# A change to a kernel

A Trainium2 kernel in Tile for eight cores. Each change is traced through the code before it is run; then its result is given, and at the end why.

## The inputs

From the reference program:

~~~python
kernel_name = 'mk_decoder_preln_d1_seqx_r4_8e9115'
~~~

The reference program's inputs, by name, type and shape, before any split over the cores:

~~~text
x: bfloat16 [2, 1024, 256]
ctx_1024: bfloat16 [2, 77, 256]
L0_attn_Wc_down: bfloat16 [256, 128]
L0_attn_Wq_up: bfloat16 [128, 256]
L0_attn_Wkv_up: bfloat16 [128, 32]
L0_attn_Wc_proj: bfloat16 [256, 256]
L0_xattn_W_qkv: bfloat16 [256, 768]
L0_xattn_b_qkv: bfloat16 [768]
L0_xattn_W_out: bfloat16 [256, 256]
L0_xattn_b_out: bfloat16 [256]
L0_ffn_gate_w: bfloat16 [14, 256]
L0_ffn_w1: bfloat16 [14, 256, 512]
L0_ffn_b1: bfloat16 [14, 512]
L0_ffn_w2: bfloat16 [14, 512, 256]
L0_ffn_b2: bfloat16 [14, 256]
~~~

## The kernel

This version passes the check below. Parts that the changes do not touch are left out, as marked.

~~~python
import numpy as np
import ml_dtypes
import concourse.bass as bass
from concourse import mybir
from concourse.dve_ops import TENSOR_ADD_SAT
BF = mybir.dt.bfloat16
F32 = mybir.dt.float32
U16 = mybir.dt.uint16
AF = mybir.ActivationFunctionType
OP = mybir.AluOpType
AX = mybir.AxisListType
I32 = mybir.dt.int32
F16 = mybir.dt.float16
ET = mybir.EngineType
BIG = 3.0e38
RZ_MIN, RZ_MAX = 1.0e-28, 1.0e28
class Plan:
    HOP = {"pe": 0.2, "act": 0.15, "dve": 0.14, "pool": 0.14, "ext": 0.0}
    def __init__(self, free, slots):
        self.ops, self.wr, self.rd = [], {}, {}
        self.free, self.slots, self.floor = dict(free), slots, 0.0
    def ext(self, key, t):
        self.add("ext", 0.0, None, (), (key,), at=t)
    def add(self, eng, dur, fn, r, w, b=0.0, at=0.0, slots=True, nb=0.0):
        o = dict(eng=eng, dur=dur, fn=fn, b=b, nb=nb, at=max(at, self.floor if eng != "ext" else 0.0), i=len(self.ops), pre={}, suc=[], ps=[])
        for k in list(r) + list(w):
# ... lines 27 to 110 left out
def input_shard_spec():
    return {"x": ("core_a", None, None), "ctx_1024": ("core_a", None, None)}
def kernel(tc, ins, outs):
    nc = tc.nc
    bf = ml_dtypes.bfloat16
    p = np.arange(128)
    mk = np.stack([np.where(p[:, None] <= 4 * np.arange(32)[None, :] + i, BIG, 0.0) for i in range(4)])
    cmask_d = nc.inline_tensor(mk.astype(bf), name="cmask_c")
    tk = np.stack([4 * p[:, None] + 512 * np.arange(2)[None, :] + i for i in range(4)])
    tok_d = nc.inline_tensor(tk.astype(np.float32), name="tok_c")
    x = ins["x"]
    ctx = ins["ctx_1024"]
    out = outs[0]
    with (
        tc.sbuf_pool(name="cst", bufs=1) as cst,
        tc.sbuf_pool(name="wk", bufs=2) as wk,
        tc.psum_pool(name="po", bufs=1) as po,
    ):
        def c(shape, dt, name):
            return cst.tile(shape, dt, name=name)
        SB_ = [po.tile([128, 1024], F32, name=f"S{i}") for i in range(2)]
        MB_ = [po.tile([128, 512], F32, name=f"M{i}") for i in range(2)]
        rot = {"s": 0, "m": 0}
        def smt():
            rot["s"] += 1
            return SB_[rot["s"] % 2]
        def misc():
            rot["m"] += 1
            return MB_[rot["m"] % 2]
        def w_(shape, dt, name):
            return wk.tile(shape, dt, name=name, tag=name)
        with tc.manual_schedule():
# ... lines 143 to 146 left out
            wkvu = c([128, 32], BF, "wkvu")
            ident = c([128, 128], BF, "ident")
            gm = c([128, 8, 256], BF, "gm")
            cmask = c([128, 32], BF, "cmask")
# ... lines 151 to 174 left out
            nc.vector.memset(eps[:], 1e-5)
            ones = c([128, 256], BF, "ones")
            nc.vector.memset(ones[:], 1.0)
            zer = c([128, 272], BF, "zer")
            nc.vector.memset(zer[:], 0.0)
            V = c([128, 8, 17], BF, "V")
            nc.gpsimd.memset(V[:, :, 16:17], 1.0)
            brow = c([128, 128], BF, "brow")
            nc.gpsimd.memset(brow[:], 0.0)
            gw = c([128, 256], BF, "gw")
            nc.gpsimd.memset(gw[:], 0.0)
            PT = {}
            for j in range(4):
                PT[0, j] = PT[1, 4 + j] = c([128, 16, 128], BF, f"PTd{j}")
            PT[1, 0] = PT[1, 2] = c([128, 16, 128], BF, "PTa")
            PT[1, 1] = PT[1, 3] = c([128, 16, 128], BF, "PTb")
            b2 = c([128, 256], BF, "b2")
            nc.gpsimd.memset(b2[:], 0.0)
            iota5 = c([128, 512], F16, "iota5")
            xg = c([128, 2, 768], BF, "xg")
            yT_ = c([128, 2, 768], BF, "yT_")
            xe = [c([128, 2, 256], BF, f"xe{i}") for i in range(4)]
            ye = [c([128, 2, 256], BF, f"ye{i}") for i in range(2)]
            hT = [c([128, 4, 256], BF, f"hT{i}") for i in range(2)]
            identf = c([128, 128], F32, "identf")
            tri = c([128, 128], BF, "tri")
            V2 = c([128, 16, 17], BF, "V2")
            wqkv = c([128, 2, 768], BF, "wqkv")
            ctxs = c([128, 256], BF, "ctxs")
            nc.sync.dma_start(out=ctxs[0:77, :], in_=ctx[0])
            nc.sync.dma_start(out=brow[0:56, :], in_=ins["L0_ffn_b1"].rearrange("e (c p) -> (e c) p", p=128))
            nc.sync.dma_start(out=brow[56:60, :], in_=bq[0:512].rearrange("(c p) -> c p", p=128))
            nc.sync.dma_start(out=gw[0:14, :], in_=ins["L0_ffn_gate_w"][:, :])
            nc.sync.dma_start(out=wqkv[:], in_=ins["L0_xattn_W_qkv"].rearrange("(k p) d -> p k d", p=128))
            wcp = c([128, 2, 256], BF, "wcp")
            nc.sync.dma_start(out=wcp[:], in_=ins["L0_attn_Wc_proj"].rearrange("(k p) d -> p k d", p=128))
            bvb = c([128, 256], BF, "bvb")
            nc.sync.dma_start(out=bvb[:], in_=bq[512:768].partition_broadcast(128))
            wout = c([128, 2, 256], BF, "wout")
            nc.sync.dma_start(out=wout[:], in_=ins["L0_xattn_W_out"].rearrange("(k p) d -> p k d", p=128))
            bob = c([128, 256], BF, "bob")
            nc.sync.dma_start(out=bob[:], in_=ins["L0_xattn_b_out"][:].partition_broadcast(128))
            nc.sync.dma_start(out=b2[0:14, :], in_=ins["L0_ffn_b2"][:, :])
            w1 = c([128, 14, 2, 512], BF, "w1")
            w2 = c([128, 14, 4, 256], BF, "w2")
            for e in range(0, 14, 2):
                nc.sync.dma_start(
                    out=w1[:, e:e + 2], in_=ins["L0_ffn_w1"][e:e + 2].rearrange("e (k p) f -> p e k f", p=128))
                nc.sync.dma_start(
                    out=w2[:, e:e + 2], in_=ins["L0_ffn_w2"][e:e + 2].rearrange("e (k p) d -> p e k d", p=128))
            xT = c([128, 2, 1024], BF, "xT")
            stx = c([128, 10, 6], F32, "stx")
# ... lines 227 to 231 left out
            KT = c([128, 8, 128], BF, "KT")
# ... lines 233 to 256 left out
            OH = c([128, 2, 2, 14], BF, "OH")
            GT = c([128, 2, 2, 14], BF, "GT")
# ... lines 259 to 261 left out
            O = [po.tile([128, 512], F32, name=f"O{t}") for t in range(2)]
            P = O[0][:, 384:440]
            pl = Plan({"act": 2.7, "pool": 2.6, "dve": 0.8, "pe": 0.4}, {"S:": 2, "M:": 2, "N:": 1})
            A = pl.add
            where = {}
            def bank(k):
                return {"S": SB_, "M": MB_, "N": O[1:]}[k[0]][where[k]]
            def bfv(k, n):
                return bank(k)[:].bitcast(BF)[:, 0:n * 128].rearrange("p (a b) -> p a b", b=128)
            def ev(eng, dst, src, r, w, n, b=0.0):
                if eng == "act":
                    A("act", n / 1200 + 0.051, lambda: nc.scalar.copy(dst, src()), r, w, b)
                else:
                    A("dve", n / 960 + 0.065, lambda: nc.vector.tensor_copy(dst, src()), r, w, b)
            def ix(i):
                return i if i < 2 else (i - 6 if i >= 8 else i + 2)
# ... lines 278 to 281 left out
            def f():
                for k in range(2):
                    nc.tensor.transpose(bfv("M:wt", 2)[:, k, :], wcd[:, k, :], ident[:])
# ... lines 285 to 289 left out
            def f():
                for k in range(2):
                    nc.tensor.matmul(bank("S:wq")[:, k * 512:k * 512 + 256], wcTc[:, k * 128:(k + 1) * 128], wqu[:], start=True, stop=True)
            A("pe", 0.43, f, ["wcTc", "wqu"], ["S:wq"])
            def f():
                for k in range(2):
                    nc.tensor.matmul(bank("S:wq")[:, 256 + k * 512:288 + k * 512], wcTc[:, k * 128:(k + 1) * 128], wkvu[:], start=True, stop=True)
# ... lines 297 to 300 left out
            def stats(i, key):
                src = xt[:, i, :] if i < 8 else xo[:, i - 8, :]
                A("dve", 0.335, lambda: nc.vector.bn_stats(stx[:, ix(i), :], src), [key], [f"st{i}"])
                A("dve", 0.075, lambda: nc.vector.bn_aggr(mvx[:, ix(i), :], stx[:, ix(i), :]), [f"st{i}"], [f"mv{i}"])
            def rstds(ids, b=0.0):
                lo, hi = min(map(ix, ids)), max(map(ix, ids)) + 1
                ks = [f"mv{i}" for i in ids]
                A("act", 0.19, lambda: nc.scalar.activation(lnx[:, lo:hi], mvx[:, lo:hi, 1], AF.Ln, bias=eps[:]), ks + ["eps"],
                  [f"ln{i}" for i in ids], b)
                A("act", 0.1, lambda: nc.scalar.activation(rsx[:, lo:hi], lnx[:, lo:hi], AF.Exp, scale=-0.5), [f"ln{i}" for i in ids],
                  [f"rs{i}" for i in ids], b)
            def ktrans(j0, n, xkey, eng, b=0.0, pk="M:"):
                for j in range(j0, j0 + n, 2):
                    def f(j=j):
                        for jj in range(2):
                            for k in range(2):
                                nc.tensor.transpose(bfv(f"{pk}x{j}", 4)[:, k * 2 + jj, :], xt[:, j + jj, k * 128:(k + 1) * 128], ident[:])
                    A("pe", 0.4 if j < 4 else 0.27, f, [xkey, "ident"], [f"{pk}x{j}"], b)
                    ev(eng, xT[:, :, j * 128:(j + 2) * 128], lambda j=j: bfv(f"{pk}x{j}", 4).rearrange("p (k a) b -> p k (a b)", k=2),
                       [f"{pk}x{j}"], [f"xT{j}"], 256 if eng == "dve" else 512, b)
            def kproj(j0, n, eng, b=0.0):
                def f():
                    for jj in range(n):
                        for k in range(2):
                            nc.tensor.matmul(bank(f"M:k{j0}")[:, jj * 32:jj * 32 + 32], xT[:, k, (j0 + jj) * 128:(j0 + jj + 1) * 128],
                                             wkv[:, k, :], start=(k == 0), stop=(k == 1))
# ... lines 327 to 341 left out
            def krept(j0, n, eng, b=0.0):
                def f():
                    for jj in range(n):
                        nc.tensor.transpose(bfv(f"M:t{j0}", n)[:, jj, :], Krep[:, j0 + jj].rearrange("p g d -> p (g d)"), ident[:])
                A("pe", 0.1 * n, f, [f"Kr{j}" for j in range(j0, j0 + n)] + ["ident"], [f"M:t{j0}"], b)
                ev(eng, KT[:, j0:j0 + n, :], lambda: bfv(f"M:t{j0}", n), [f"M:t{j0}"], [f"KT{j}" for j in range(j0, j0 + n)],
                   128 * n // (2 if eng == "dve" else 1), b)
            xoT = [c([128, 2, 128], BF, f"xoT{t}") for t in range(2)]
            qn = [c([128, 256], BF, f"qn{t}") for t in range(2)]
            qT = [c([128, 2, 128], BF, f"qT{t}") for t in range(2)]
            def tr2(key, src, r, dst, w, eng, b=0.0):
                def f():
                    for k in range(2):
                        nc.tensor.transpose(bfv(key, 2)[:, k, :], src[:, k * 128:(k + 1) * 128], ident[:])
                A("pe", 0.15, f, r + ["ident"], [key], b)
                ev(eng, dst, lambda: bfv(key, 2), [key], w, 128 if eng == "dve" else 256, b)
            def queries(t, e1, e2, e3, b=0.0):
                qk = "M:" if t == 0 else "N:"
                tr2(f"N:xo{t}", xo[:, t, :], ["xo"], xoT[t][:], [f"xoT{t}"], e1, b)
                def f():
                    for k in range(2):
                        nc.tensor.matmul(bank(f"{qk}q{t}")[:, 0:256], xoT[t][:, k, :], wqc[:, k, :], start=(k == 0), stop=(k == 1))
# ... lines 364 to 404 left out
            NK = ["N:xo0", "N:qt0", "N:xo1", "N:q1", "N:qt1"]
            def attn(t, bb):
                def A(eng, dur, fn, r, w, b=0.0, slots=True):
                    pl.add(eng, dur, fn, r, w, slots=slots, b=bb)
# ... lines 409 to 420 left out
                        def f(j=j, lo=lo, w=w, st=st, n=n, g0=g0, sk=sk):
                            Sv = bank(sk)[:, 0:n * st].rearrange("p (g s) -> p g s", g=n)[:, :, 0:2 * w]
                            for q in range(n):
                                nc.tensor.matmul(Sv[:, q, :], KT[:, j, :], qz[t][:, g0 + q, :, lo:128], start=True, stop=True)
                        A("pe", n * 2 * w / 1950 + 0.02, f, [f"KT{j}"] + [f"qz{t}.{g}" for g in range(g0, g0 + n, 2)], [sk])
                        def f(j=j, lo=lo, w=w, st=st, n=n, g0=g0, sk=sk):
                            Sv = bank(sk)[:, 0:n * st].rearrange("p (g s) -> p g s", g=n)[:, :, 0:2 * w]
                            dst = PT[t, j][:].rearrange("p (c g) w -> p g c w", c=2)[:, g0:g0 + n, :, lo:128]
                            nc.scalar.activation(dst, Sv.rearrange("p g (c w) -> p g c w", c=2), AF.Exp)
                        A("act", n * 2 * w / 1200 + 0.051, f, [sk], pk)
                        if d >= 0:
                            def f(j=j, lo=lo, n=n, g0=g0):
                                strip = PT[t, j][:].rearrange("p (c g) w -> p g c w", c=2)[:, g0:g0 + n, :, lo:lo + 32]
                                nc.vector.tensor_tensor(
                                    strip, strip, cmask[:].unsqueeze(1).unsqueeze(1).to_broadcast([128, n, 2, 32]), op=OP.min)
                            A("dve", n * 32 / 960 + 0.065, f, pk + ["cmask"], pk)
                        def f(j=j, n=n, g0=g0):
                            for g in range(g0, g0 + n):
                                for h in (g, 8 + g):
                                    nc.tensor.matmul(O[t][:, h * 17:(h + 1) * 17], PT[t, j][:, h, :], V[:, j, :],
                                                     start=False, stop=(j == 4 * t + 3), skip_group_check=True)
                        A("pe", n * 2 * 0.026, f, pk + [f"V{j}"] + ([f"Pz{d}"] if d > 0 else []) + [f"O{t}"], [f"O{t}"])
            def xprep(A):
                def f():
                    mb = bank("M:cx")[:].bitcast(BF)
                    nc.tensor.transpose(mb[:, 0:128], brow[:], ident[:])
                    for k in range(2):
                        nc.tensor.transpose(mb[:, 128 + k * 128:128 + k * 128 + 77], ctxs[0:77, k * 128:(k + 1) * 128],
                                            ident[0:77, 0:77])
# ... lines 450 to 453 left out
                def f():
                    for cc in range(2):
                        for k in range(2):
                            nc.tensor.matmul(bank("M:xk")[:, cc * 77:(cc + 1) * 77], wqkv[:, k, 256 + cc * 128:256 + (cc + 1) * 128],
                                             ctxT[:, k, :], start=(k == 0), stop=(k == 1))
# ... lines 459 to 466 left out
                def f():
                    for k in range(2):
                        nc.tensor.matmul(bank("M:xv")[0:77, 0:256], ctxT[:, k, :], wqkv[:, k, 512:768], start=(k == 0), stop=(k == 1))
# ... lines 470 to 478 left out
                def f():
                    for k in range(2):
                        nc.tensor.transpose(bank("M:gt")[:, k * 128:(k + 1) * 128], gwc[:, k * 128:(k + 1) * 128], identf[:])
# ... lines 482 to 484 left out
                def f():
                    for kk in range(2):
                        for cc in range(2):
                            nc.tensor.transpose(bfv("M:wo", 4)[:, 2 * cc + kk, :], wout[:, kk, cc * 128:(cc + 1) * 128], ident[:])
                A("pe", 0.3, f, ["wout", "ident"], ["M:wo"])
                A("dve", 0.33, lambda: nc.vector.tensor_copy(woT[:], bfv("M:wo", 4)), ["M:wo"], ["woT"])
                A("pool", 0.1, lambda: nc.gpsimd.tensor_copy(gTb[:, 0], gT[:]), ["gT"], ["gTh"])
                A("pool", 0.1, lambda: nc.gpsimd.tensor_tensor(gTb[:, 1], gT[:], gTb[:, 0], op=OP.subtract), ["gT", "gTh"], ["gTl"])
                def f():
                    for kk in range(2):
                        for n, (cc, a) in enumerate([(0, 0), (0, 1), (1, 0), (1, 1)]):
                            nc.tensor.matmul(bank("M:wg")[:, kk * 14:kk * 14 + 14], woT[:, 2 * cc + kk, :], gTb[:, a, cc, :],
                                             start=(n == 0), stop=(n == 3))
# ... lines 498 to 500 left out
                A("dve", 0.1, lambda: nc.vector.tensor_tensor(Wg[:, 1], wgv(), Wg[:, 0], op=OP.subtract), ["M:wg", "Wgh"], ["Wg"])
                A("pool", 0.09, lambda: nc.gpsimd.iota(iota[:], pattern=[[1, 14]], base=0, channel_multiplier=0,
                                                       allow_small_or_imprecise_dtypes=True), [], ["iota"])
                A("pool", 0.135, lambda: nc.gpsimd.memset(tri[:], 1.0), [], ["tri0"])
                A("pool", 0.24, lambda: nc.gpsimd.affine_select(
                    tri[:], tri[:], pattern=[[1, 128]], compare_op=OP.is_gt, fill=0.0, base=0, channel_multiplier=-1), ["tri0"], ["tri"])
                A("pool", 0.5, lambda: nc.gpsimd.iota(iota5[:], pattern=[[1, 512]], base=0, channel_multiplier=0,
                                                      allow_small_or_imprecise_dtypes=True), [], ["iota5"], -5)
                A("pool", 0.455, lambda: nc.gpsimd.memset(xg[:, :, 512:768], 0.0), [], ["xgz"], -5)
                for i in range(2):
                    A("pool", 0.455, lambda i=i: nc.gpsimd.memset(ye[i][:], 0.0), [], [f"yez{i}"], -5)
            memo = {}
            def chain(t, e1, b, A=A, bank=bank, exact=False):
                sk, qs = ("S:", 512) if t else ("M:", 128)
                def T_(name, shape, dt):
                    if (name, t) not in memo:
                        memo[name, t] = c(shape, dt, f"{name}_{t}")
                    return memo[name, t]
                def bfv(k, n):
                    return bank(k)[:].bitcast(BF)[:, 0:n * 128].rearrange("p (a b) -> p a b", b=128)
                def ev(eng, dst, src, r, w, n, b=0.0):
                    f = nc.scalar.copy if eng == "act" else nc.vector.tensor_copy
                    A(eng, n / 1200 + 0.051 if eng == "act" else n / 960 + 0.065, lambda: f(dst, src()), r, w, b)
                def tr2(key, src, r, dst, w, eng, b=0.0):
                    def f():
                        for k in range(2):
                            nc.tensor.transpose(bfv(key, 2)[:, k, :], src[:, k * 128:(k + 1) * 128], ident[:])
                    A("pe", 0.15, f, r + ["ident"], [key], b)
                    ev(eng, dst, lambda: bfv(key, 2), [key], w, 128 if eng == "dve" else 256, b)
                def k(name):
                    return f"{name}.{t}"
                def normalize(src, skey, idx, tag):
                    rz = rzs[:, idx, :]
                    y = T_("y" + tag, [128, 16, 16], BF)
                    v = lambda: src().rearrange("p (h d) -> p h d", h=16)
                    A("dve", 0.165, lambda: nc.vector.reciprocal(rz, v()[:, :, 16]), [skey], [k("rz" + tag)], b)
                    A("dve", 0.335, lambda: nc.vector.tensor_tensor(y[:], v()[:, :, 0:16], rz.unsqueeze(2).to_broadcast([128, 16, 16]),
                                                                    op=OP.mult), [skey, k("rz" + tag)], [k("y" + tag)], b)
                    yT = T_("yT" + tag, [128, 2, 128], BF)
                    tr2(k("M:yt" + tag), y[:].rearrange("p h d -> p (h d)"), [k("y" + tag)], yT[:], [k("yT" + tag)], e1, b)
                    return yT
                def bn2(src, r, tag):
                    st = T_("st" + tag, [128, 6], F32)
                    mv = T_("mv" + tag, [128, 2], F32)
                    rr = T_("rr" + tag, [128, 2], F32)
                    A("dve", 0.335, lambda: nc.vector.bn_stats(st[:], src()), r, [k("st" + tag)], b)
                    A("dve", 0.075, lambda: nc.vector.bn_aggr(mv[:], st[:]), [k("st" + tag)], [k("mv" + tag)], b)
                    A("act", 0.19, lambda: nc.scalar.activation(rr[:, 1:2], mv[:, 1:2], AF.Ln, bias=eps[:]), [k("mv" + tag)], [k("l" + tag)], b)
                    A("act", 0.1, lambda: nc.scalar.activation(rr[:, 0:1], rr[:, 1:2], AF.Exp, scale=-0.5), [k("l" + tag)], [k("r" + tag)], b)
                    return mv, rr
                yT = normalize(lambda: O[t][:, 0:272], f"O{t}", t, "a")
                def f():
                    for kk in range(2):
                        nc.tensor.matmul(bank(k(sk + "pr"))[:, 0:256], yT[:, kk, :], wcp[:, kk, :], start=False, stop=(kk == 1),
                                         skip_group_check=True)
# ... lines 556 to 567 left out
                def f():
                    for cc in range(2):
                        for kk in range(2):
                            nc.tensor.matmul(bank(k(sk + "q2"))[:, cc * qs:cc * qs + 128], wqkv[:, kk, cc * 128:(cc + 1) * 128],
                                             xT2[:, kk, :], start=(kk == 0), stop=(kk == 1))
# ... lines 573 to 583 left out
                if exact:
                    for cc in range(2):
                        S = SB_[0]
# ... lines 587 to 602 left out
                        def f(xk=xk, cc=cc, q=q):
                            for g in range(4 * q, 4 * q + 4):
                                nc.tensor.matmul(bank(xk)[0:77, g * 128:(g + 1) * 128], k2z[:, cc, g, :], q2[:, cc, :],
                                                 start=True, stop=True)
# ... lines 607 to 612 left out
                        def f(cc=cc, q=q):
                            for h in range(8 * cc + 4 * q, 8 * cc + 4 * q + 4):
                                nc.tensor.matmul(O[t][:, h * 17:(h + 1) * 17], P2[0:77, h, :], V2[0:77, h, :], start=True, stop=True)
                        A("pe", 0.11, f, [k(f"P2{cc}{q}"), "V2"], [f"O{t}"], b)
                yT2 = normalize(lambda: O[t][:, 0:272], f"O{t}", 2 + t, "b")
                def f():
                    for kk in range(2):
                        nc.tensor.matmul(bank(k(sk + "ow"))[:, 0:256], yT2[:, kk, :], wout[:, kk, :], start=(kk == 0), stop=(kk == 1))
# ... lines 621 to 626 left out
                def f():
                    for kk in range(2):
                        nc.tensor.transpose(bank(k("M:x1"))[:, kk * 128:(kk + 1) * 128], x1b[:, t, kk * 128:(kk + 1) * 128], identf[:])
                A("pe", 0.3, f, [k("x1b"), "identf"], [k("M:x1")], b)
                ev("dve", x1T[:], lambda: bank(k("M:x1"))[:, 0:256], [k("M:x1")], [k("x1T")], 256, b)
                def f():
                    for kk in range(2):
                        nc.tensor.matmul(bank(k("M:l1"))[:, 0:14], x1T[:, kk * 128:(kk + 1) * 128], gT[:, kk, :], start=(kk == 0), stop=(kk == 1))
                A("pe", 0.15, f, [k("x1T"), "gT"], [k("M:l1")], b)
                A("dve", 0.08, lambda: nc.vector.tensor_copy(lg1[:], bank(k("M:l1"))[:, 0:14]), [k("M:l1")], [k("lg1")], b)
                def f():
                    for kk in range(2):
                        for a in range(2):
                            nc.tensor.matmul(bank(k("M:lg"))[:, 0:14], yT2[:, kk, :], Wg[:, a, kk, :], start=(kk + a == 0), stop=(kk + a == 2))
# ... lines 641 to 653 left out
                def f():
                    if t == 0:
                        nc.tensor.matmul(P[:, 0:56], zer[:, 0:128], zer[:, 0:56], start=True, stop=False, skip_group_check=True)
                    for kk in range(2):
                        nc.tensor.matmul(P[:, 14 * t:14 * t + 14], tri[:], OH[:, t, kk, :], start=False, stop=False, skip_group_check=True)
                        nc.tensor.matmul(P[:, 42:56], ones[:, 0:128], OH[:, t, kk, :], start=False, stop=(t == 1), skip_group_check=True)
                        if t == 0:
                            nc.tensor.matmul(P[:, 14:28], ones[:, 0:128], OH[:, t, kk, :], start=False, stop=False, skip_group_check=True)
                        nc.tensor.matmul(P[:, 0:42], ones[:, 0:128], GT[:, t, kk, :].unsqueeze(1).to_broadcast([128, 3, 14]),
                                         start=False, stop=(t == 1), skip_group_check=True)
# ... lines 664 to 670 left out
            def weights(t):
                m8, r2, lg = post[t]
                nm = c([128, 1], F32, f"nm{t}")
                ee = c([128, 14], F32, f"ee{t}")
                zz = c([128, 1], F32, f"zz{t}")
                e2 = c([128, 2], F32, f"e2{t}")
                s2 = c([128, 1], F32, f"s2{t}")
                dn = c([128, 1], F32, f"dn{t}")
                nc.gpsimd.tensor_scalar(nm[:], m8[:, 0:1], r2[:, 0:1], -1.0, op0=OP.mult, op1=OP.mult)
                nc.scalar.activation(ee[:], lg[:], AF.Exp, bias=nm[:], scale=r2[:, 0:1], accum_out=zz[:])
                nc.scalar.activation(e2[:], m8[:, 0:2], AF.Exp, bias=nm[:], scale=r2[:, 0:1], accum_out=s2[:])
                post[t] = (zz, s2, e2, dn)
            def weights2(t):
                zz, s2, e2, dn = post[t]
                nc.vector.tensor_scalar(dn[:], zz[:], 1e-10, s2[:], op0=OP.mult, op1=OP.max)
                nc.vector.reciprocal(dn[:], dn[:])
                nc.vector.tensor_scalar(wts[:, t, :], e2[:], dn[:], None, op0=OP.mult)
# ... lines 688 to 725 left out
            OF = [c([128, 16, 17], F32, f"OF{t}") for t in range(2)]
            with tc.If(fl[0] < 128, preferred_fallthrough_block=False):
# ... lines 728 to 731 left out
                for t in range(2):
                    with tc.For_i(0, 16, 1) as i:
# ... lines 734 to 745 left out
                        for j in range(8):
                            nc.tensor.matmul(MB_[0][:, 0:17], fpT[:, j, :], V[:, j, :], start=(j == 0), stop=(j == 7))
                        nc.vector.tensor_copy(OF[t][:, bass.ds(i, 1), :], MB_[0][:, 0:17].unsqueeze(1))
                    nc.vector.tensor_copy(O[t][:, 0:272].rearrange("p (c g d) -> p g c d", c=2, g=8),
                                          OF[t][:].rearrange("p (g c) d -> p g c d", c=2))
                    seen = {}
                    def bank2(k):
                        if k not in seen:
                            n = sum(q[0] == k[0] for q in seen)
                            seen[k] = (SB_ if k[0] == "S" else MB_)[n % 2]
                        return seen[k]
                    chain(t, "dve", 0.0, A=lambda eng, dur, fn, r, w, b=0.0: fn(), bank=bank2, exact=True)
            def run(g, n=None):
                k = 0
                for _ in g:
                    k += 1
                    if n is not None and k >= n:
                        return True
                return False
            cn = c([1, 2, 14], I32, "cn")
            nc.vector.tensor_scalar(cn[:, 0, :], P[0:1, 42:56], 1.0, None, op0=OP.max)
            prod = c([128, 2, 2, 14], F32, "prod")
            nc.vector.tensor_tensor(prod[:], OH[:], P[:, 0:28].rearrange("p (t e) -> p t e", t=2).unsqueeze(2).to_broadcast([128, 2, 2, 14]), op=OP.mult)
            nc.vector.tensor_copy(cn[:, 1, :], P[0:1, 28:42])
            sl = c([128, 4], F32, "sl")
            nc.vector.reduce_sum(sl[:], prod[:].rearrange("p t c e -> p (t c) e"), axis=AX.X)
            Sm = c([128, 4, 512], BF, "Sm")
            Ss = c([128, 2, 512], BF, "Ss")
            for q in range(4):
                nc.vector.tensor_scalar(Sm[:, q, :], iota5[:], sl[:, q:q + 1], None, op0=OP.is_equal)
                if q % 2:
                    nc.vector.tensor_tensor(Ss[:, q // 2, :], Sm[:, q - 1, :], Sm[:, q, :], op=OP.add)
            for t in range(2):
                weights(t)
            nc.scalar.preload_act_table_set("gelu_and_others")
            why = "a core has 256 tokens, so a count is at most 256 and an offset at most 512"
            def load(eng_t, row, e0, e1, mx):
                _, v = nc.values_load_multi_w_load_instructions(
                    cn[:, row, e0:e1], engines=[eng_t], min_val=1 - row, max_val=mx, skip_runtime_bounds_check_because=why)
                return list(v)
            peN = [nc.tensor.shape_register(i) for i in range(14)]
            peB = [nc.tensor.shape_register(14 + i) for i in range(14)]
            acH = [nc.scalar.shape_register(i) for i in range(14)]
            acY = [nc.scalar.shape_register(14 + i) for i in range(14)]
            NP, NA, FD = [], [], []
            def regs_pe(e0, e1):
                NP.extend(load(ET.PE, 0, e0, e1, 256))
                for e in range(e0, e1):
                    nc.tensor.move_shape([peN[e], peB[e]], [[(1, NP[e])], [(0, NP[e])]])
            def regs_act(e0, e1):
                NA.extend(load(ET.Activation, 0, e0, e1, 256))
                for e in range(e0, e1):
                    nc.scalar.move_shape([acH[e], acY[e]], [[(1, NA[e]), (256, 4)], [(1, NA[e]), (256, 2)]])
            def regs_dve(e0, e1):
                FD.extend(load(ET.DVE, 1, e0, e1, 512))
            xgp = smt()
            for t in range(2):
                for dc in range(2):
                    nc.tensor.matmul(xgp[:, dc * 512:(dc + 1) * 512], xnb[:, t, dc * 128:(dc + 1) * 128], Ss[:, t, :],
                                     start=(t == 0), stop=(t == 1))
            regs_pe(0, 4)
            nc.scalar.copy(xg[:, 0, 0:512], xgp[:, 0:512])
            nc.vector.tensor_copy(xg[:, 1, 0:512], xgp[:, 512:1024])
            regs_act(0, 4)
            regs_dve(0, 4)
            YB_ = O
            def st0(e):
                nc.vector.tensor_copy(xe[e % 4][:], xg[:, :, bass.ds(FD[e], 256)])
            def st1(e):
                S = smt()
                for fc in range(4):
                    o = S[:, fc * 256:(fc + 1) * 256].shape_from_register(peN[e])
                    for k in range(2):
                        nc.tensor.matmul(o, w1[:, e, k, fc * 128:(fc + 1) * 128], xe[e % 4][:, k, :].shape_from_register(peN[e]),
                                         start=(k == 0), stop=False)
                    nc.tensor.matmul(o, brow[:], ident[:, 4 * e + fc:4 * e + fc + 1].to_broadcast([128, 256]).shape_from_register(peB[e]),
                                     start=False, stop=True)
                nc.scalar.activation(hT[e % 2][:].shape_from_register(acH[e]),
                                     S[:].rearrange("p (c n) -> p c n", c=4).shape_from_register(acH[e]), AF.Gelu)
            def st2(e):
                mv_ = YB_[e % 2][:].rearrange("p (c n) -> p c n", c=2)
                for dc in range(2):
                    o = mv_[:, dc, :].shape_from_register(peN[e])
                    for fc in range(4):
                        nc.tensor.matmul(o, w2[:, e, fc, dc * 128:(dc + 1) * 128], hT[e % 2][:, fc, :].shape_from_register(peN[e]),
                                         start=(fc == 0), stop=(fc == 3))
                nc.scalar.activation(ye[e % 2][:].shape_from_register(acY[e]), mv_.shape_from_register(acY[e]), AF.Copy)
            def st3(e):
                nc.vector.tensor_copy(yT_[:, :, bass.ds(FD[e], 256)], ye[e % 2][:])
            G = c([128, 2, 512], BF, "G")
            Ga = c([128, 2, 512], BF, "Ga")
            wTs = c([128, 2, 128], BF, "wTs")
            wgb = c([128, 2, 128], BF, "wgb")
            GTs = c([128, 2, 4, 128], BF, "GTs")
            wpr = c([128, 2, 2, 14], F32, "wpr")
            def side():
                for t in range(2):
                    nc.vector.tensor_scalar(Ga[:, t], Sm[:, 2 * t], wts[:, t, 0:1], None, op0=OP.mult)
                    nc.vector.scalar_tensor_tensor(G[:, t], Sm[:, 2 * t + 1], wts[:, t, 1:2], Ga[:, t], op0=OP.mult, op1=OP.add)
                    yield
                    m = misc()
                    mb = m[:].bitcast(BF)[:, 0:512].rearrange("p (c b) -> p c b", c=4)
                    for q in range(4):
                        nc.tensor.transpose(mb[:, q, :], G[:, t, q * 128:(q + 1) * 128], ident[:])
                    nc.vector.tensor_copy(GTs[:, t], mb)
                    yield
                nc.gpsimd.memset(wgb[:], 0.0)
                nc.gpsimd.tensor_tensor(wpr[:], OH[:], wts[:].unsqueeze(3).to_broadcast([128, 2, 2, 14]), op=OP.mult)
                nc.gpsimd.tensor_tensor(wgb[:, :, 0:14], wpr[:, :, 0], wpr[:, :, 1], op=OP.add)
                yield
                m = misc()
                mb = m[:].bitcast(BF)[:, 0:256].rearrange("p (c b) -> p c b", c=2)
                for t in range(2):
                    nc.tensor.transpose(mb[:, t, :], wgb[:, t, :], ident[:])
                nc.vector.tensor_copy(wTs[:], mb)
                yield
                for t in range(2):
                    m = misc()[:, 0:256]
                    nc.tensor.matmul(m[:], wTs[:, t, :], b2[:], start=True, stop=True)
                    nc.vector.tensor_tensor(hb[:, t], m[:], hh[:, t], op=OP.add)
                    yield
            for t in range(2):
                weights2(t)
            sd = side()
            st0(0)
            st0(1)
            st0(2)
            st1(0)
            regs_dve(4, 8)
            regs_act(4, 8)
            regs_pe(4, 8)
            for e in range(14):
                if e == 2:
                    regs_dve(8, 12)
                    regs_act(8, 12)
                    regs_pe(8, 12)
                if e == 4:
                    regs_dve(12, 14)
                    regs_act(12, 14)
                    regs_pe(12, 14)
                if e + 3 < 14:
                    st0(e + 3)
                if e < 13:
                    st1(e + 1)
                st2(e)
                if e >= 1:
                    st3(e - 1)
                if e >= 4:
                    run(sd, 1)
            run(sd)
            st3(13)
            S = smt()
            sb = S[:].bitcast(BF)[:, 0:1024].rearrange("p (q d) -> p q d", q=4)
            for q in range(4):
                for dc in range(2):
                    nc.tensor.transpose(sb[:, q, dc * 128:(dc + 1) * 128], yT_[:, dc, q * 128:(q + 1) * 128], ident[:])
            yn = c([128, 4, 256], BF, "yn")
            nc.scalar.copy(yn[:, 0:2], sb[:, 0:2])
            nc.vector.tensor_copy(yn[:, 2:4], sb[:, 2:4])
            res = c([128, 2, 256], F32, "res")
            for t in range(2):
                m = misc()
                for q in range(4):
                    nc.tensor.matmul(m[:, 0:256], GTs[:, t, q, :], yn[:, q, :], start=(q == 0), stop=(q == 3))
                nc.vector.custom_op(TENSOR_ADD_SAT, out=res[:, t], in0=m[:, 0:256], in1=hb[:, t], s0=100.0, s1=-100.0)
                nc.vector.tensor_tensor(mine[:, t], res[:, t], x2[:, t], op=OP.add)
        every = c([128, 8, 512], BF, "every")
        with tc.collective(replica_groups=[list(range(8))], shared_outs=[every[:]], sems=1) as cc:
            (recv,) = cc.sems
            cc.remote_dma_broadcast_einops(every[:], mine[:].rearrange("p t d -> p (t d)"), remote_sem=recv, repeat="R p f -> S p R f")
            cc.wait_inc(recv, 16, acquire=[every[:]])
        ev = every[:].rearrange("p (b i) (t d) -> p b i t d", b=2, t=2)
        for b in range(2):
            for t in range(2):
                dst = out[b, t * 512:(t + 1) * 512, :].rearrange("(p i) d -> p i d", i=4)
                nc.sync.dma_start(out=dst, in_=ev[:, b, :, t, :])
~~~

## The check

Each version is built for the chip and then run in the instruction-level simulator with its race detector on. The run must end, and the outputs must be finite and agree with the reference within bounds. A version can fail by a data race, a semaphore race, a deadlock, NaN or inf, wrong values, a read of memory that it has not written, or a refusal by the build. The simulator fills memory that was never written with NaN and refuses most reads of bytes that still belong to an earlier tile. Tile gives a tile its slot at its first write; tiles of one tag take their slots in the order in which the code first writes them, while other ready work may be reordered; a deadlock over slots is found when the kernel is built.

## Change 1, to the kernel above

~~~diff
--- before.py
+++ after.py
@@ -129,7 +129,8 @@
         def c(shape, dt, name):
             return cst.tile(shape, dt, name=name)
         SB_ = [po.tile([128, 1024], F32, name=f"S{i}") for i in range(2)]
-        MB_ = [po.tile([128, 512], F32, name=f"M{i}") for i in range(2)]
+        MM = po.tile([128, 1024], F32, name="MM")
+        MB_ = [MM[:, 0:512], MM[:, 512:1024]]
         rot = {"s": 0, "m": 0}
         def smt():
             rot["s"] += 1
@@ -193,9 +194,7 @@
             iota5 = c([128, 512], F16, "iota5")
             xg = c([128, 2, 768], BF, "xg")
             yT_ = c([128, 2, 768], BF, "yT_")
-            xe = [c([128, 2, 256], BF, f"xe{i}") for i in range(4)]
-            ye = [c([128, 2, 256], BF, f"ye{i}") for i in range(2)]
-            hT = [c([128, 4, 256], BF, f"hT{i}") for i in range(2)]
+            b1r = c([128, 4, 512], BF, "b1r")
             identf = c([128, 128], F32, "identf")
             tri = c([128, 128], BF, "tri")
             V2 = c([128, 16, 17], BF, "V2")
@@ -214,6 +213,9 @@
             nc.sync.dma_start(out=wout[:], in_=ins["L0_xattn_W_out"].rearrange("(k p) d -> p k d", p=128))
             bob = c([128, 256], BF, "bob")
             nc.sync.dma_start(out=bob[:], in_=ins["L0_xattn_b_out"][:].partition_broadcast(128))
+            for q in range(4):
+                n = 4 if q < 2 else 3
+                nc.sync.dma_start(out=b1r[32 * q:32 * q + 1, 0:n], in_=ins["L0_ffn_b1"][q::4, :].unsqueeze(0))
             nc.sync.dma_start(out=b2[0:14, :], in_=ins["L0_ffn_b2"][:, :])
             w1 = c([128, 14, 2, 512], BF, "w1")
             w2 = c([128, 14, 4, 256], BF, "w2")
@@ -507,8 +509,6 @@
                 A("pool", 0.5, lambda: nc.gpsimd.iota(iota5[:], pattern=[[1, 512]], base=0, channel_multiplier=0,
                                                       allow_small_or_imprecise_dtypes=True), [], ["iota5"], -5)
                 A("pool", 0.455, lambda: nc.gpsimd.memset(xg[:, :, 512:768], 0.0), [], ["xgz"], -5)
-                for i in range(2):
-                    A("pool", 0.455, lambda i=i: nc.gpsimd.memset(ye[i][:], 0.0), [], [f"yez{i}"], -5)
             memo = {}
             def chain(t, e1, b, A=A, bank=bank, exact=False):
                 sk, qs = ("S:", 512) if t else ("M:", 128)
@@ -762,15 +762,16 @@
                     if n is not None and k >= n:
                         return True
                 return False
-            cn = c([1, 2, 14], I32, "cn")
-            nc.vector.tensor_scalar(cn[:, 0, :], P[0:1, 42:56], 1.0, None, op0=OP.max)
+            cnN = c([1, 14], I32, "cnN")
+            cnF = c([1, 14], I32, "cnF")
             prod = c([128, 2, 2, 14], F32, "prod")
-            nc.vector.tensor_tensor(prod[:], OH[:], P[:, 0:28].rearrange("p (t e) -> p t e", t=2).unsqueeze(2).to_broadcast([128, 2, 2, 14]), op=OP.mult)
-            nc.vector.tensor_copy(cn[:, 1, :], P[0:1, 28:42])
             sl = c([128, 4], F32, "sl")
-            nc.vector.reduce_sum(sl[:], prod[:].rearrange("p t c e -> p (t c) e"), axis=AX.X)
             Sm = c([128, 4, 512], BF, "Sm")
             Ss = c([128, 2, 512], BF, "Ss")
+            nc.vector.tensor_scalar(cnN[:], P[0:1, 42:56], 1.0, None, op0=OP.max)
+            nc.vector.tensor_tensor(prod[:], OH[:], P[:, 0:28].rearrange("p (t e) -> p t e", t=2).unsqueeze(2).to_broadcast([128, 2, 2, 14]), op=OP.mult)
+            nc.vector.tensor_copy(cnF[:], P[0:1, 28:42])
+            nc.vector.reduce_sum(sl[:], prod[:].rearrange("p t c e -> p (t c) e"), axis=AX.X)
             for q in range(4):
                 nc.vector.tensor_scalar(Sm[:, q, :], iota5[:], sl[:, q:q + 1], None, op0=OP.is_equal)
                 if q % 2:
@@ -779,59 +780,65 @@
                 weights(t)
             nc.scalar.preload_act_table_set("gelu_and_others")
             why = "a core has 256 tokens, so a count is at most 256 and an offset at most 512"
-            def load(eng_t, row, e0, e1, mx):
+            def load(eng_t, src, e0, e1, mn, mx):
                 _, v = nc.values_load_multi_w_load_instructions(
-                    cn[:, row, e0:e1], engines=[eng_t], min_val=1 - row, max_val=mx, skip_runtime_bounds_check_because=why)
+                    src[:, e0:e1], engines=[eng_t], min_val=mn, max_val=mx, skip_runtime_bounds_check_because=why)
                 return list(v)
             peN = [nc.tensor.shape_register(i) for i in range(14)]
-            peB = [nc.tensor.shape_register(14 + i) for i in range(14)]
-            acH = [nc.scalar.shape_register(i) for i in range(14)]
-            acY = [nc.scalar.shape_register(14 + i) for i in range(14)]
+            acN = [nc.scalar.shape_register(i) for i in range(14)]
             NP, NA, FD = [], [], []
-            def regs_pe(e0, e1):
-                NP.extend(load(ET.PE, 0, e0, e1, 256))
-                for e in range(e0, e1):
-                    nc.tensor.move_shape([peN[e], peB[e]], [[(1, NP[e])], [(0, NP[e])]])
-            def regs_act(e0, e1):
-                NA.extend(load(ET.Activation, 0, e0, e1, 256))
-                for e in range(e0, e1):
-                    nc.scalar.move_shape([acH[e], acY[e]], [[(1, NA[e]), (256, 4)], [(1, NA[e]), (256, 2)]])
+            for e in range(0, 14, 4):
+                NP.extend(load(ET.PE, cnN, e, min(e + 4, 14), 1, 256))
+                NA.extend(load(ET.Activation, cnN, e, min(e + 4, 14), 1, 256))
+            def regs_pe(e):
+                nc.tensor.move_shape([peN[e]], [[(1, NP[e])]])
+            def regs_act(e):
+                nc.scalar.move_shape([acN[e]], [[(1, NA[e]), (256, 2)]])
             def regs_dve(e0, e1):
-                FD.extend(load(ET.DVE, 1, e0, e1, 512))
-            xgp = smt()
+                FD.extend(load(ET.DVE, cnF, e0, e1, 0, 512))
+            for e in range(4):
+                regs_pe(e)
+                regs_act(e)
             for t in range(2):
                 for dc in range(2):
-                    nc.tensor.matmul(xgp[:, dc * 512:(dc + 1) * 512], xnb[:, t, dc * 128:(dc + 1) * 128], Ss[:, t, :],
+                    nc.tensor.matmul(SB_[dc][:, 0:512], xnb[:, t, dc * 128:(dc + 1) * 128], Ss[:, t, :],
                                      start=(t == 0), stop=(t == 1))
-            regs_pe(0, 4)
-            nc.scalar.copy(xg[:, 0, 0:512], xgp[:, 0:512])
-            nc.vector.tensor_copy(xg[:, 1, 0:512], xgp[:, 512:1024])
-            regs_act(0, 4)
             regs_dve(0, 4)
+            regs_dve(4, 8)
+            nc.scalar.copy(xg[:, 0, 0:512], SB_[0][:, 0:512])
+            nc.vector.tensor_copy(xg[:, 1, 0:512], SB_[1][:, 0:512])
             YB_ = O
+            xe = [PT[0, q // 4][:, 4 * (q % 4):4 * (q % 4) + 4].rearrange("p a b -> p (a b)").rearrange("p (k n) -> p k n", k=2) for q in range(8)]
+            hT = [PT[0, 2 + q // 2][:, 8 * (q % 2):8 * (q % 2) + 8].rearrange("p a b -> p (a b)").rearrange("p (k n) -> p k n", k=4) for q in range(4)]
+            ye = [PT[1, 0][:, 4 * q:4 * q + 4].rearrange("p a b -> p (a b)").rearrange("p (k n) -> p k n", k=2) for q in range(4)]
+            HB_ = [MM, SB_[0], SB_[1]]
             def st0(e):
-                nc.vector.tensor_copy(xe[e % 4][:], xg[:, :, bass.ds(FD[e], 256)])
+                nc.vector.tensor_copy(xe[e % 8], xg[:, :, bass.ds(FD[e], 256)])
             def st1(e):
-                S = smt()
+                S = HB_[e % 3]
+                xs = xe[e % 8] if e else xg[:, :, 0:256]
+                r = 32 * (e % 4)
                 for fc in range(4):
                     o = S[:, fc * 256:(fc + 1) * 256].shape_from_register(peN[e])
                     for k in range(2):
-                        nc.tensor.matmul(o, w1[:, e, k, fc * 128:(fc + 1) * 128], xe[e % 4][:, k, :].shape_from_register(peN[e]),
+                        nc.tensor.matmul(o, w1[:, e, k, fc * 128:(fc + 1) * 128], xs[:, k, :].shape_from_register(peN[e]),
                                          start=(k == 0), stop=False)
-                    nc.tensor.matmul(o, brow[:], ident[:, 4 * e + fc:4 * e + fc + 1].to_broadcast([128, 256]).shape_from_register(peB[e]),
+                    nc.tensor.matmul(o, b1r[r:r + 1, e // 4, fc * 128:(fc + 1) * 128], ones[r:r + 1, :].shape_from_register(peN[e]),
                                      start=False, stop=True)
-                nc.scalar.activation(hT[e % 2][:].shape_from_register(acH[e]),
-                                     S[:].rearrange("p (c n) -> p c n", c=4).shape_from_register(acH[e]), AF.Gelu)
+                for q in range(2):
+                    nc.scalar.activation(
+                        hT[e % 4][:, 2 * q:2 * q + 2, :].shape_from_register(acN[e]),
+                        S[:, q * 512:(q + 1) * 512].rearrange("p (c n) -> p c n", c=2).shape_from_register(acN[e]), AF.Gelu)
             def st2(e):
                 mv_ = YB_[e % 2][:].rearrange("p (c n) -> p c n", c=2)
                 for dc in range(2):
                     o = mv_[:, dc, :].shape_from_register(peN[e])
                     for fc in range(4):
-                        nc.tensor.matmul(o, w2[:, e, fc, dc * 128:(dc + 1) * 128], hT[e % 2][:, fc, :].shape_from_register(peN[e]),
+                        nc.tensor.matmul(o, w2[:, e, fc, dc * 128:(dc + 1) * 128], hT[e % 4][:, fc, :].shape_from_register(peN[e]),
                                          start=(fc == 0), stop=(fc == 3))
-                nc.scalar.activation(ye[e % 2][:].shape_from_register(acY[e]), mv_.shape_from_register(acY[e]), AF.Copy)
+                nc.scalar.activation(ye[e % 4].shape_from_register(acN[e]), mv_.shape_from_register(acN[e]), AF.Copy)
             def st3(e):
-                nc.vector.tensor_copy(yT_[:, :, bass.ds(FD[e], 256)], ye[e % 2][:])
+                nc.vector.tensor_copy(yT_[:, :, bass.ds(FD[e], 256)], ye[e % 4])
             G = c([128, 2, 512], BF, "G")
             Ga = c([128, 2, 512], BF, "Ga")
             wTs = c([128, 2, 128], BF, "wTs")
@@ -840,68 +847,55 @@
             wpr = c([128, 2, 2, 14], F32, "wpr")
             def side():
                 for t in range(2):
-                    nc.vector.tensor_scalar(Ga[:, t], Sm[:, 2 * t], wts[:, t, 0:1], None, op0=OP.mult)
-                    nc.vector.scalar_tensor_tensor(G[:, t], Sm[:, 2 * t + 1], wts[:, t, 1:2], Ga[:, t], op0=OP.mult, op1=OP.add)
-                    yield
                     m = misc()
                     mb = m[:].bitcast(BF)[:, 0:512].rearrange("p (c b) -> p c b", c=4)
                     for q in range(4):
                         nc.tensor.transpose(mb[:, q, :], G[:, t, q * 128:(q + 1) * 128], ident[:])
                     nc.vector.tensor_copy(GTs[:, t], mb)
-                    yield
-                nc.gpsimd.memset(wgb[:], 0.0)
-                nc.gpsimd.tensor_tensor(wpr[:], OH[:], wts[:].unsqueeze(3).to_broadcast([128, 2, 2, 14]), op=OP.mult)
-                nc.gpsimd.tensor_tensor(wgb[:, :, 0:14], wpr[:, :, 0], wpr[:, :, 1], op=OP.add)
-                yield
                 m = misc()
                 mb = m[:].bitcast(BF)[:, 0:256].rearrange("p (c b) -> p c b", c=2)
                 for t in range(2):
                     nc.tensor.transpose(mb[:, t, :], wgb[:, t, :], ident[:])
                 nc.vector.tensor_copy(wTs[:], mb)
-                yield
                 for t in range(2):
                     m = misc()[:, 0:256]
                     nc.tensor.matmul(m[:], wTs[:, t, :], b2[:], start=True, stop=True)
                     nc.vector.tensor_tensor(hb[:, t], m[:], hh[:, t], op=OP.add)
-                    yield
+            st1(0)
+            for e in range(1, 8):
+                st0(e)
+            for e in range(4, 14):
+                regs_pe(e)
+                regs_act(e)
+            st1(1)
             for t in range(2):
                 weights2(t)
-            sd = side()
-            st0(0)
-            st0(1)
-            st0(2)
-            st1(0)
-            regs_dve(4, 8)
-            regs_act(4, 8)
-            regs_pe(4, 8)
+            regs_dve(8, 12)
+            regs_dve(12, 14)
+            nc.gpsimd.memset(wgb[:], 0.0)
+            nc.gpsimd.tensor_tensor(wpr[:], OH[:], wts[:].unsqueeze(3).to_broadcast([128, 2, 2, 14]), op=OP.mult)
+            nc.gpsimd.tensor_tensor(wgb[:, :, 0:14], wpr[:, :, 0], wpr[:, :, 1], op=OP.add)
+            for t in range(2):
+                nc.gpsimd.tensor_scalar(Ga[:, t], Sm[:, 2 * t], wts[:, t, 0:1], None, op0=OP.mult)
+                nc.gpsimd.tensor_scalar(G[:, t], Sm[:, 2 * t + 1], wts[:, t, 1:2], None, op0=OP.mult)
+                nc.gpsimd.tensor_tensor(G[:, t], G[:, t], Ga[:, t], op=OP.add)
             for e in range(14):
-                if e == 2:
-                    regs_dve(8, 12)
-                    regs_act(8, 12)
-                    regs_pe(8, 12)
-                if e == 4:
-                    regs_dve(12, 14)
-                    regs_act(12, 14)
-                    regs_pe(12, 14)
-                if e + 3 < 14:
-                    st0(e + 3)
-                if e < 13:
-                    st1(e + 1)
+                if e < 12:
+                    st1(e + 2)
                 st2(e)
-                if e >= 1:
-                    st3(e - 1)
-                if e >= 4:
-                    run(sd, 1)
-            run(sd)
-            st3(13)
-            S = smt()
-            sb = S[:].bitcast(BF)[:, 0:1024].rearrange("p (q d) -> p q d", q=4)
+                if 0 < e < 7:
+                    st0(e + 7)
+                st3(e)
+                if e == 11:
+                    side()
+            sb = [SB_[q // 2][:].bitcast(BF)[:, (q % 2) * 256:(q % 2) * 256 + 256] for q in range(4)]
+            sp = [SB_[q][:].bitcast(BF)[:, 0:512].rearrange("p (q d) -> p q d", q=2) for q in range(2)]
             for q in range(4):
                 for dc in range(2):
-                    nc.tensor.transpose(sb[:, q, dc * 128:(dc + 1) * 128], yT_[:, dc, q * 128:(q + 1) * 128], ident[:])
+                    nc.tensor.transpose(sb[q][:, dc * 128:(dc + 1) * 128], yT_[:, dc, q * 128:(q + 1) * 128], ident[:])
             yn = c([128, 4, 256], BF, "yn")
-            nc.scalar.copy(yn[:, 0:2], sb[:, 0:2])
-            nc.vector.tensor_copy(yn[:, 2:4], sb[:, 2:4])
+            nc.scalar.copy(yn[:, 0:2], sp[0])
+            nc.vector.tensor_copy(yn[:, 2:4], sp[1])
             res = c([128, 2, 256], F32, "res")
             for t in range(2):
                 m = misc()
@@ -909,13 +903,12 @@
                     nc.tensor.matmul(m[:, 0:256], GTs[:, t, q, :], yn[:, q, :], start=(q == 0), stop=(q == 3))
                 nc.vector.custom_op(TENSOR_ADD_SAT, out=res[:, t], in0=m[:, 0:256], in1=hb[:, t], s0=100.0, s1=-100.0)
                 nc.vector.tensor_tensor(mine[:, t], res[:, t], x2[:, t], op=OP.add)
-        every = c([128, 8, 512], BF, "every")
-        with tc.collective(replica_groups=[list(range(8))], shared_outs=[every[:]], sems=1) as cc:
-            (recv,) = cc.sems
-            cc.remote_dma_broadcast_einops(every[:], mine[:].rearrange("p t d -> p (t d)"), remote_sem=recv, repeat="R p f -> S p R f")
-            cc.wait_inc(recv, 16, acquire=[every[:]])
-        ev = every[:].rearrange("p (b i) (t d) -> p b i t d", b=2, t=2)
-        for b in range(2):
+        every = [c([128, 8, 256], BF, f"every{t}") for t in range(2)]
+        with tc.collective(replica_groups=[list(range(8))], shared_outs=[every[0][:], every[1][:]], sems=2) as cc:
             for t in range(2):
-                dst = out[b, t * 512:(t + 1) * 512, :].rearrange("(p i) d -> p i d", i=4)
-                nc.sync.dma_start(out=dst, in_=ev[:, b, :, t, :])
+                cc.remote_dma_broadcast_einops(every[t][:], mine[:, t], remote_sem=cc.sems[t], repeat="R p f -> S p R f")
+            for t in range(2):
+                cc.wait_inc(cc.sems[t], 16, acquire=[every[t][:]])
+                for b in range(2):
+                    dst = out[b, t * 512:(t + 1) * 512, :].rearrange("(p i) d -> p i d", i=4)
+                    (nc.sync if b else nc.scalar).dma_start(out=dst, in_=every[t][:].rearrange("p (b i) d -> p b i d", b=2)[:, b])
~~~

### Trace

1. Hunks in order, without judgement.
- PSUM: two `M{i}` tiles become one tile `MM` of 1024 F32, and `MB_` holds its halves.
- `xe`, `ye`, `hT` tiles go; `b1r` [128,4,512] BF arrives with four DMAs.
- The `ye` memsets on the pool engine go.
- `cn` splits into `cnN` and `cnF`.
- `load` takes a source tile. All N values load early, `peB` goes, and `acH`/`acY` merge into `acN`.
- The gather product moves to `SB_[0]` and `SB_[1]`.
- `xe`, `hT`, `ye` become views of `PT`; `HB_` has three buffers; the bias matmul uses K=1.
- `side` becomes a plain function, and G moves to gpsimd.
- The expert loop is reordered.
- The tail transposes use both SB tiles.
- `every` splits in two, with two semaphores and output DMAs inside the collective.

2. PSUM. `SB_` is two tiles of 4096 B, so 4 banks; `MM` is 4096 B, 2 banks; `O` is 2 banks. The total is 8 of 8, as before. Each `MB_` half is 2048 B, one bank, so `bank("M:...")` still lands in one bank. Later `[:]`, `bitcast` and slices act on an access pattern instead of a tile, which the printed uses allow.

3. Bias rows. `ins["L0_ffn_b1"][q::4, :]` of 14 rows gives 0,4,8,12; 1,5,9,13; 2,6,10; 3,7,11, so n = 4,4,3,3 agrees. Row e sits at partition 32*(e%4), index e//4: e=13 is partition 32, index 3, written by q=1; e=11 is partition 96, index 2. Only these single partitions are read, so the unwritten rest of `b1r` is never touched. `ones` is memset on all 128 partitions.

4. Is K=1 at partition 32*(e%4) legal? The Trainium skill (TensorE) puts operand starts at 0/32/64/96, and both operands start at r. Its PSUM page warns about different row tiles writing one bank at once. In `st1` a K=128 matmul, which occupies every row group, stands before each group's bias matmul; the four bias matmuls of one expert share r. Bias matmuls of different row tiles meet in one bank only across experts that share an `HB_` buffer, and the gelu reads that bank between them, so the tile dependencies order them and the warned case does not arise.

5. Accumulation bits. For fc=0 the `start=(k == 0)` matmul clears the bank, k=1 adds, bias adds; then fc=1 clears the bits in the same bank when group 0 is finished. Data stays. fc=2,3 use the other bank.

6. Views. `PT[0, q // 4]` with q=7 gives PT[0,1], heads 12:16, 512 elements, as 2x256. `hT` q=3 is PT[0,3], heads 8:16, as 4x256. `ye` q=3 is PT[1,0], heads 12:16. No two views overlap. Attention is the earlier reader and writer of these tiles and precedes in code order, so the tile dependencies order the reuse.

7. Does the removed `ye` memset expose unwritten bytes? `st3` copies all 256 columns although ACT wrote only N. PT[1,0] is also PT[1,2]; both are off-diagonal for t=1, whose exp writes `lo:128`. The lines fixing `lo` and the groups are partly left out, but every head of V's product reads `PT[t, j][:, h, :]` whole, for h = g and 8+g, so the tile was fully written before being read there. Stale columns are finite attention weights.

8. Can stale columns reach the output? Expert e writes FD[e] to FD[e]+255, and expert e+1 then overwrites from FD[e]+count. With counts 30 and 40, columns 30..255 of expert 0 are replaced starting at 30. Expert 13 reaches FD[13]+256, at least 512. A zero count writes one false column, replaced by the next expert; if expert 13 is empty its offset is 512, outside the read range. The tail reads only columns 0:512.

9. Expert 0 reads `xg[:, :, 0:256]` directly. Its offset counts assignments to smaller experts, through GT; there are none, so 0. The filling line for GT is left out, but the original use as exclusive offset requires this.

10. Loop by hand. Before it: `st1(0)`, `st0(1..7)`, `st1(1)`. Trip 0: `st1(2)` in SB_[1], `st2(0)`, `st3(0)`. Trip 1: `st1(3)` in MM, `st2(1)`, `st0(8)` into xe[0], never used before, `st3(1)`. Trip 6: `st1(8)` reads xe[0]; `st0(13)` goes into xe[5], whose `st1(5)` ran in trip 3. Trip 11: `st1(13)` in SB_[0], `st2(11)`, `st3(11)`, then `side`, reusing MM after the gelu of e=12. Trips 12 and 13 only drain. hT slots: e=4 overwrites slot 0 at trip 2, after `st2(0)`. Every overwrite follows its reader in code order.

11. Registers. FD is loaded 0..7, then 8..13 before the loop, so index 13 exists when `st0(13)` runs. `regs_pe` covers 0..3, then 4..13; `st1(4)` comes in trip 2. The pattern (1,N),(256,2) fits each half of hT and S, and ye and `mv_`. DVE now holds 14 offsets, where about 11 were live before, and PE and ACT load 14 each. The Trainium skill does not say how many registers there are; the growth is modest.

12. Does `peN` fit the moving `ones[r:r+1, :]`? Step 1, N elements of 256 ones: the same values at each column as the old zero-step form.

13. gpsimd. `tensor_scalar` and `tensor_tensor` have SBUF operands only: Sm, wts, Ga, G, OH, wpr, wgb. No PSUM operand appears. `weights2` writes wts before. Each core works on its own partitions, so the in-place add crosses no core. Sm rows are one-hot in different slots, so rounding each product to BF before the add changes nothing.

14. Tail. `sb[q]` is BF columns 0:256 or 256:512 of SB_[q//2], and `sp` reads 0:512, filled by four transposes of unit step and even start. yn ordering is kept.

15. Collective. `every[t]` is [128,8,256], source `mine[:, t]` is [128,256]; each broadcast has its own semaphore and its own wait for 16, so neither's increments can satisfy the other's wait. Output DMAs follow the `acquire` of the tile they read. Slot (b i) with t maps to the same rows as before. Whether the builder objects to DMAs inside the block cannot be read from printed lines.

16. Space: xe 4 KiB, ye 2 KiB and hT 4 KiB leave, b1r 4 KiB comes; no pressure.

17. No fault followed through to a failure. The riskiest new access is `st3` reading all of `ye` without its memset, closed by the full earlier attention write of PT[1,0] and by the ascending overwrite in `yT_`. Remaining doubt is a builder refusal over partition 96, registers or the collective block. The forecast is a pass.

Verdict before the run: it passes the check (chance of passing: 73 in 100).

### Result

The version was refused by the build.

~~~text
AssertionError: this matmul with shape_from_register operands is refused. Verified on hardware, with 128 partitions in rhs and in out at tile_position (0, 0): bf16 without a perf_mode; fp8 DoubleRow / DoubleRowSwInterleave without is_transpose. Got perf_mode=None, rhs dtype bfloat16, 1 partitions in rhs and 128 in out at (0, 0), is_transpose=false on TRN2
~~~

## Trying a fix

The message concerns a bf16 matmul with `shape_from_register` operands: `rhs` has 1 partition, `out` has 128, at (0, 0). Only `st1`'s new bias matmul fits: its moving operand is `ones[r:r+1, :]`, and for expert 0 `r = 32 * (0 % 4) = 0`, the first expert built. The form admitted needs 128 partitions in both. Step 4 asked only about start partitions, step 12 only about the step. Other experts make the same slip at rows 32, 64 and 96; the `w1` and `w2` matmuls already span 128. A repair that keeps a bias matmul with `shape_from_register` operands must contract over all partitions yet select one row. `b1r[:, e // 4]` holds up to four experts' rows, so plain `ones` would sum them. A one-row selector and zero-filled `b1r` keep `peN` and leave `peB` removed.

~~~diff
--- before.py
+++ after.py
@@ -196,4 +196,9 @@
             yT_ = c([128, 2, 768], BF, "yT_")
             b1r = c([128, 4, 512], BF, "b1r")
+            nc.gpsimd.memset(b1r[:], 0.0)
+            sel = c([128, 4, 256], BF, "sel")
+            nc.vector.memset(sel[:], 0.0)
+            for q in range(4):
+                nc.vector.memset(sel[32 * q:32 * q + 1, q, :], 1.0)
             identf = c([128, 128], F32, "identf")
             tri = c([128, 128], BF, "tri")
@@ -818,5 +823,4 @@
                 S = HB_[e % 3]
                 xs = xe[e % 8] if e else xg[:, :, 0:256]
-                r = 32 * (e % 4)
                 for fc in range(4):
                     o = S[:, fc * 256:(fc + 1) * 256].shape_from_register(peN[e])
@@ -824,5 +828,5 @@
                         nc.tensor.matmul(o, w1[:, e, k, fc * 128:(fc + 1) * 128], xs[:, k, :].shape_from_register(peN[e]),
                                          start=(k == 0), stop=False)
-                    nc.tensor.matmul(o, b1r[r:r + 1, e // 4, fc * 128:(fc + 1) * 128], ones[r:r + 1, :].shape_from_register(peN[e]),
+                    nc.tensor.matmul(o, b1r[:, e // 4, fc * 128:(fc + 1) * 128], sel[:, e % 4, :].shape_from_register(peN[e]),
                                      start=False, stop=True)
                 for q in range(2):
~~~

Both operands and the output now span 128 partitions. Selector `e % 4` is one only at row `32 * (e % 4)`, where `b1r` holds expert e; every other product is finite zero. The DMAs follow the memset of `b1r`. `sel` costs 2 KiB per partition, against 6 KiB net released by the change. The selector's overlapping memsets stay on the vector engine. What remains is a hidden refusal: 14 offsets on DVE, or output DMAs inside the collective block. Chance of passing: 70 in 100.

The patched version passed the check.

The run confirms that the refusal is gone and the outputs agree, so neither the 14 DVE offsets nor the DMAs in the collective block are refused; the patched version was not run on a chip. The patch cures the fault, giving up the one-partition bias matmul, with 2 KiB for `sel` and a memset before the `b1r` DMAs. No other printed matmul needs it. "Step 4 asked only about start partitions" is false: it also weighed "different row tiles"; step 12 also compared counts and values.

## Why change 1 failed

The deciding rule comes from the message: a matmul with `shape_from_register` operands is accepted only in forms verified on hardware, with all 128 partitions in rhs and in out at tile position (0, 0), for bf16 without a `perf_mode`. Before the change the bias used `brow[:]` and a column of `ident` broadcast to [128, 256] with `peB[e]`, so all 128 partitions took part and the form was met.

On a chip. The build refuses this version, so no program exists and nothing reaches a chip.

The trace in hindsight. Step 4 closed on start partitions and row tiles, and step 12 on the step, the count and the values of the columns; neither asked what a matmul whose shape comes from a register requires of its partition count. Step 17 listed "partition 96, registers" as doubt, but that doubt did not reach the partition count. Visible before the run: in the original expert loop each `shape_from_register` matmul (`w1`, `brow`, `w2`) spans 128 partitions, and this was the only one reduced to one. The exact limit is printed only in the message.

Step 13 holds: rounding each product to BF is harmless because the one-hot slots differ, and the old fused form read `Ga` already rounded as well, so only the second term's path changed. Step 16 omitted the `every` split, which is size neutral: 8*512 against 2*8*256 elements. Of the doubts of step 17, the pass says nothing about a one-partition matmul at partition 96, because the patch has none. Step 7 calls the stale columns attention weights, which, where the `tc.If` branch does not run, is true only until a slot of `ye` is reused: from expert 4 on they can also be outputs of an earlier expert, equally finite. Step 8 says that a zero count writes one false column. That is true of the write to `ye`, but `st3` still copies 256 columns into `yT_`; the next expert starts at the same offset and replaces all of them.

To carry over. When a matmul with `shape_from_register` operands is given a narrower rhs, check its partition count and tile position against the form the builder accepts, here 128 partitions in rhs and out at (0, 0), and not only its start partition and column count.
